# A change to a kernel

A Trainium2 kernel in raw Bass. Each change is traced through the code before it is run; then its result is given, and at the end why.

## The inputs

From the reference program:

~~~python
kernel_name = 'mk_early_fusion_d1_tok_img1024_r4_aae693'
~~~

The reference program's inputs, by name, type and shape:

~~~text
x: float32 [64, 3, 96, 96]
txt: float32 [64, 77, 256]
L0_tok_W: float32 [256, 768]
L0_tok_b: float32 [256]
L0_tok_cls_token: float32 [1, 1, 256]
L0_tok_pos_enc: float32 [1, 37, 256]
L0_attn_W_in: float32 [256, 1024]
L0_attn_conv_w: float32 [512, 4]
L0_attn_conv_b: float32 [512]
L0_attn_W_x: float32 [512, 48]
L0_attn_W_dt: float32 [16, 512]
L0_attn_b_dt: float32 [512]
L0_attn_A_log: float32 [512, 16]
L0_attn_D: float32 [512]
L0_attn_W_out: float32 [512, 256]
L0_ffn_index_b: int32 [512]
L0_ffn_index_t: int32 [512]
L0_ffn_sw1: float32 [128, 256]
L0_ffn_sb1: float32 [128]
L0_ffn_sw2: float32 [128, 256]
L0_ffn_sb2: float32 [128]
L0_ffn_sw3: float32 [256, 128]
L0_ffn_sb3: float32 [256]
L0_ffn_s_ln_g: float32 [128]
L0_ffn_s_ln_b: float32 [128]
L0_ffn_sg_w: float32 [1, 256]
L0_ffn_sg_b: float32 [1]
L0_ffn_eg_w: float32 [8, 256]
L0_ffn_eg_b: float32 [8]
L0_ffn_exp_bias: float32 [8]
L0_ffn_ew1: float32 [8, 128, 256]
L0_ffn_eb1: float32 [8, 128]
L0_ffn_ew2: float32 [8, 128, 256]
L0_ffn_eb2: float32 [8, 128]
L0_ffn_ew3: float32 [8, 256, 128]
L0_ffn_eb3: float32 [8, 256]
L0_ffn_sel_ln_g: float32 [128]
L0_ffn_sel_ln_b: float32 [128]
~~~

## The kernel

This version passes the check below. Parts that the changes do not touch are left out, as marked.

~~~python
from contextlib import ExitStack
import concourse.bass as bass
from concourse import mybir
ALU = mybir.AluOpType
ACT = mybir.ActivationFunctionType
AX = mybir.AxisListType
F32 = mybir.dt.float32
I32 = mybir.dt.int32
P = 128
EPS = 1e-5
BIG = 1e30
A_TOP = -1e-26
ON_POOL = (1, 4, 6, 9, 11, 13)
def fusion_kernel(nc, x_patches, txt_t, tok_w, tok_b, cls_t, pos_t, w_in, conv_w, conv_b, w_x, w_dt, b_dt,
                  a_log, d_skip, w_out, index_b, index_t, sw1, sb1, sw2, sb2, sw3, sb3, s_ln_g, s_ln_b,
                  gate_w, sg_b, eg_b, exp_bias, ew1, eb1, ew2, eb2, ew3, eb3, sel_ln_g, sel_ln_b, out):
    GROUPS, _, FK, IMG2 = x_patches.shape
    SEQ = 2
    IMG = IMG2 // SEQ
    TXT = txt_t.shape[-1]
    T = 1 + IMG + TXT
    TOK = SEQ * T
    DM = out.shape[2]
    DC = DM // P
    DI = d_skip.shape[0] * d_skip.shape[1]
    CH = DI // P
    NQ = 4
    DQ = P // NQ
# ... lines 29 to 33 left out
    TAPS = conv_w.shape[2]
    PAD = TAPS - 1
    R = w_dt.shape[0]
    H = sw3.shape[0]
    BATCH = GROUPS * SEQ
    ROWS = BATCH * T
    XRING, SLOTS, HRING = 8, 2, 4
    LEAD = 3
    M = index_b.shape[0] * index_b.shape[1]
    MT = M // P
    E = gate_w.shape[2] - 1
# ... lines 45 to 51 left out
    out_groups = out.rearrange("(g s) t d -> g t s d", s=SEQ)
    out_rows = out.rearrange("b t d -> (b t) d")
    with ExitStack() as whole:
        def sem(name):
            return whole.enter_context(nc.semaphore(name))
        def sb_in(stack, name, shape, dt=F32):
            return stack.enter_context(nc.sbuf_tensor(name, shape, dt))
        psum = whole.enter_context(nc.psum_tensor("psum", [P, 8, 512], F32))
# ... lines 60 to 70 left out
        with ExitStack() as ctx:
# ... lines 72 to 94 left out
            ident = sb("ident", [P, P])
# ... lines 96 to 135 left out
            ob = sb("ob", [P, SEQ, DM])
            e1 = sb("e1", [P, DC, E * H])
            e2 = sb("e2", [P, DC, E * H])
            e3 = sb("e3", [P, E, DM])
# ... lines 140 to 144 left out
            selb_e = sb("selb_e", [P, E, E])
# ... lines 146 to 155 left out
            hot = sb("hot", [P, MT, E])
# ... lines 157 to 164 left out
            eb1b = in_conv[:, 0:E * H]
            eb2b = in_conv[:, E * H:2 * E * H]
            eb3r = in_conv[0:E, 2 * E * H:2 * E * H + DM]
            eb3x = in_conv[0:E, 2 * E * H + DM:2 * E * H + 2 * DM]
            in_delta = delta4[:].rearrange("p h j c t -> p (h j c t)")
            a2 = in_delta[:, 0:2 * E * H].rearrange("p (m e h) -> p m e h", m=2, e=E)
# ... lines 171 to 173 left out
            at = in_u[:, 0:2 * E * H].rearrange("p (m e h) -> p m e h", m=2, e=E)
            xm = in_u[:, 2 * E * H:2 * E * H + MT * DM].rearrange("p (m d) -> p m d", m=MT)
            in_ring = xr[:].rearrange("p k j t -> p (k j t)")
            a1 = in_ring[:, 0:MT * E * H].rearrange("p (m e h) -> p m e h", m=MT, e=E)
# ... lines 178 to 180 left out
            xmt = cbc[:].rearrange("p a n t -> p (a n t)")[:, 0:DC * MT * P].rearrange("p (k m t) -> p k m t", k=DC, m=MT)
# ... lines 182 to 185 left out
            YB, AB, BB, CB = 4, 5, 6, 7
# ... lines 187 to 212 left out
            gw_in = sem("gw_in")
            ew_in = sem("ew_in")
            eb_in = sem("eb_in")
            pool_c = sem("pool_c")
# ... lines 217 to 223 left out
            xmt_ev = sem("xmt_ev")
            gate_mm = sem("gate_mm")
            gate_act = sem("gate_act")
            gate_step = sem("gate_step")
            hot_mm = sem("hot_mm")
            hot_ev = sem("hot_ev")
            h12_mm = sem("h12_mm")
            a_done = sem("a_done")
            at_done = sem("at_done")
            shared_done = sem("shared_done")
            gated_1 = sem("gated_1")
# ... lines 235 to 237 left out
            eb3_mm = sem("eb3_mm")
            eb3_done = sem("eb3_done")
# ... lines 240 to 246 left out
            GW = [(gw[:], gate_w), (gb[:, 0:1], sg_b.partition_broadcast(P)), (gb[:, 1:], eg_b.partition_broadcast(P)),
                  (xb[:], exp_bias.partition_broadcast(P)), (selg[:], sel_ln_g), (selb[:], sel_ln_b)]
            GW_IN = 16 * len(GW)
            EW = [(e1[:], ew1), (e2[:], ew2), (e3[:], ew3)]
            EW_IN = 16 * len(EW)
            EB = [(eb1b, eb1.partition_broadcast(P)), (eb2b, eb2.partition_broadcast(P)), (eb3r, eb3)]
            EB_IN = 16 * len(EB)
            GATE_STEPS = 17
# ... lines 255 to 304 left out
            x2t_ev = sem("x2t_ev")
# ... lines 306 to 318 left out
            o_done = sem("o_done")
            out_out = sem("out_out")
# ... lines 321 to 339 left out
            def runs(g):
                return not isinstance(g, int) or 0 <= g < GROUPS
            def over_steps(e, body, first=None, ready=None, last=None):
                turns = (GROUPS - 8) // HRING
                for i in range(-2, 3):
                    if i == -2 and first is not None:
                        first()
                    else:
                        body(i, i % HRING)
                    if i == -1 and ready is not None:
                        ready()
# ... lines 351 to 357 stand in the diff
            def product_done(e, i, k):
                if k in ON_POOL:
                    e.wait_ge(c_pool, N_POOL * i + ON_POOL.index(k) + 1)
                else:
                    e.wait_ge(c_dve, N_DVE * i + ON_DVE.index(k) + 1)
            with nc.Block() as block:
                @block.sync
                def _(sp):
                    def load_patches(g):
                        sp.dma_start(xp[:], x_patches[g]).then_inc(xp_in, 16)
                    def load_text(g, r):
                        for s in range(SEQ):
                            sp.dma_start(h0[:, r, :, s * T + 1 + IMG:(s + 1) * T], txt_t[g, :, :, s]).then_inc(txt_in, 16)
                    def keep_u(half):
                        rows = u_scratch[half].rearrange("j d x -> (j d) x")
                        sp.dma_start(rows, u[:, 2 * half:2 * half + 2].rearrange("p c t -> p (c t)")).then_inc(u_out_s[half], 16)
                    def delta_rows(half):
                        return delta_scratch[half].rearrange("j d (z t) -> (j d) z t", t=T)
                    def keep_delta(half):
                        sp.dma_start(delta_rows(half)[:, :, 1:],
                                     delta[:, 2 * half:2 * half + 2].rearrange("p c (s t) -> p (c s) t", s=SEQ)[:, :, 1:]
                                     ).then_inc(delta_out_s[half], 16)
                    def spread(scratch, dst, half, done):
                        rows = scratch[half].rearrange("j d x -> d j x")
                        for q in range(NQ):
                            sp.dma_start(dst[q * DQ:(q + 1) * DQ, half].rearrange("p j c t -> p j (c t)"),
                                         rows).then_inc(done[half], 16)
                    def spread_half(g, half):
                        need(sp, dbu_done, UNITS * (g - 1) + UNITS // 2 * (half + 1))
                        need(sp, exp_done, UNITS * (g - 1) + UNITS // 2 * (half + 1))
                        sp.wait_ge(u_out_s[half], 16 * (g + 1))
                        spread(u_scratch, u4, half, u_in)
                        sp.wait_ge(delta_out_s[half], 16 * (g + 2))
# ... lines 391 to 396 left out
                    def body(i, r):
                        p = (r + 1) % 2
                        if runs(i + 3):
                            sp.wait_ge(tok_mm, i + 3)
                            load_patches(i + 3)
                        if runs(i + 1):
                            sp.wait_ge(dbl_ev, i + 2)
                            sp.dma_start(bc_scratch[p], dbl[0:2 * NS, :]).then_inc(bc_out, 16)
                            sp.wait_ge(bc_out, 16 * (i + 2))
                            rows_out(bbc, p, 0, b_in)
                            rows_out(cbc, p, NS, c_in)
                            for half in range(2):
                                sp.wait_ge(delta_done, 2 * i + 3 + half)
                                keep_delta(half)
                            for half in range(2):
                                sp.wait_ge(u_done, 2 * i + 3 + half)
                                keep_u(half)
                            spread_half(i + 1, 0)
                        if runs(i + 3):
                            need(sp, h2_mm, i)
                            sp.wait_ge(cent_mm, i + 3)
                            load_text(i + 3, (r + 3) % HRING)
                        if runs(i - 3):
                            sp.wait_ge(o_done, i - 2)
                            sp.dma_start(out_groups[i - 3], ob[0:T]).then_inc(out_out, 16)
                        if runs(i - 1):
                            sp.wait_ge(h2_ev, i)
                            sp.dma_start(h2_groups[i - 1], h2[0:T, p]).then_inc(h2_out, 16)
# ... lines 425 to 427 left out
                    for dst, src in token_loads:
                        sp.dma_start(dst, src).then_inc(token_in, 16)
                    load_text(0, 0)
                    for dst, src in conv_loads:
                        sp.dma_start(dst, src).then_inc(conv_in, 16)
                    for dst, src in const_loads:
                        sp.dma_start(dst, src).then_inc(const_in, 16)
                    sp.dma_start(raw[:, 0], index_b).then_inc(idx_in, 16)
                    sp.dma_start(raw[:, 1], index_t).then_inc(idx_in, 16)
                    sp.wait_ge(const_pool, CONST_POOL)
                    for half in range(2):
                        sp.dma_start(delta_scratch[half].rearrange("j d x -> (j d) x"),
                                     delta[:, 2 * half:2 * half + 2].rearrange("p c t -> p (c t)")).then_inc(delta_out_s[half], 16)
                    def experts():
                        for dst, src in GW:
                            sp.dma_start(dst, src).then_inc(gw_in, 16)
                        for dst, src in EW:
                            sp.dma_start(dst, src).then_inc(ew_in, 16)
                    def expert_biases():
                        sp.wait_ge(conv_mm, 2 * GROUPS)
# ... lines 448 to 453 stand in the diff
                def _(pe):
                    def project(p, bank, at):
                        for c in range(2):
                            for k in range(DC):
                                mm = pe.matmul(bank[:, c], win[:, k, at + c * P:at + (c + 1) * P], xh[:, p, k],
                                               start=(k == 0), stop=(k == DC - 1))
                        return mm
                    def tokens(g):
                        pe.wait_ge(xp_in, 16 * (g + 1))
                        need(pe, xs_done, 2 * g)
                        for c in range(DC):
                            for k in range(FK):
                                mm = pe.matmul(tok_ps[:, c], tokw[:, k, c * P:(c + 1) * P], xp[:, k],
                                               start=(k == 0), stop=(k == FK - 1))
                        mm.then_inc(tok_mm, 1)
                    def center(g, r):
                        pe.wait_ge(img_done, g + 1)
                        pe.wait_ge(txt_in, 16 * SEQ * (g + 1))
                        for c in range(DC):
                            for k in range(DC):
                                mm = pe.matmul(pair(CB)[:, c], (cent_d if c == k else neg_mean)[:], h0[:, r, k],
                                               start=(k == 0), stop=(k == DC - 1))
                        mm.then_inc(cent_mm, 1)
                    def var(g):
                        pe.wait_ge(sq_done, g + 1)
                        for k in range(DC):
                            mm = pe.matmul(var_ps, mean_w[:], sq[:, k], start=(k == 0), stop=(k == DC - 1))
                        mm.then_inc(var_mm, 1)
                    def proj_x(g, p, half):
                        if half == 0:
                            pe.wait_ge(xh_done, g + 1)
                        elif runs(g - 4):
                            pe.wait_ge(x2t_ev, g - 3)
# ... lines 487 to 489 left out
                    def convolve(g, half):
# ... lines 491 to 493 left out
                        for c in range(2):
                            at = 2 * half + c
# ... lines 496 to 498 left out
                            mm = pe.matmul(pair(CB)[:, c], conv_d[:, at, TAPS], ones[:], start=False, stop=True)
                        mm.then_inc(conv_mm, 1)
                    def proj_z(g, p, half):
# ... lines 502 to 507 left out
                        project(p, pair(BB), (CH + 2 * half) * P).then_inc(z_mm, 1)
                    def proj_bcdt(g, p):
# ... lines 510 to 516 left out
                        for c in range(CH):
                            mm = pe.matmul(dbl_ps, wx[:, c], xs[:, p, c], start=(c == 0), stop=(c == CH - 1))
                        mm.then_inc(dbl_mm, 1)
                    def proj_delta(g):
# ... lines 521 to 527 left out
                        for half in range(2):
                            for c in range(2):
                                mm = pe.matmul(dt_bank(half)[:, c], wdt[32:33 + R, (2 * half + c) * P:(2 * half + c + 1) * P],
                                               dbl[32:33 + R, :], start=True, stop=True)
                            mm.then_inc(dt_mm, 1)
                        if isinstance(g, int) and g == 0:
                            fold_means()
                    def reduce_states(i, r, k):
# ... lines 536 to 542 left out
                        for j in range(J):
                            mm = pe.matmul(y_ps[j * DQ:(j + 1) * DQ], fold[:], xr[:, k % XRING, j],
                                           start=False, stop=(n == NI - 1))
                        mm.then_inc(red_mm, 1)
                    def out_proj(g, r):
                        pe.wait_ge(y_done, CH // 2 * (g + 1))
                        if runs(g - 2):
                            pe.wait_ge(o_done, g - 1)
                        else:
                            pe.wait_ge(delta_done, 2 * g + 5)
                        for s in range(SEQ):
# ... lines 554 to 556 left out
                            for c in range(CH):
                                mm = pe.matmul(h2_ps[:, s], y[:, r % 2, c, s * T:(s + 1) * T], wout[:, c],
                                               start=False, stop=(c == CH - 1))
                        mm.then_inc(h2_mm, 1)
                    def h2_turn(g):
                        pe.wait_ge(h2n_done, g + 1)
                        if runs(g + 3):
                            pe.wait_ge(delta_done, 2 * g + 8)
                        elif runs(g + 2):
                            pe.wait_ge(sz_done, 2 * GROUPS)
                        else:
                            pe.wait_ge(x2t_ev, g)
                        for k in range(DC):
                            for s in range(SEQ):
                                mm = pe.transpose(x2t_ps[:, k, s], h2n[0:T, s, k * P:(k + 1) * P], ident[0:T, 0:T])
                        mm.then_inc(x2t_mm, 1)
                    def ffn_in(g):
                        pe.wait_ge(x2t_ev, g + 1)
                        if runs(g + 1):
                            pe.wait_ge(h2_ev, g + 2)
                        else:
                            pe.wait_ge(o_done, g)
                        for s in range(SEQ):
                            for k in range(DC):
                                pe.matmul(f12_ps[:, s], x2t[:, k, s], w12[:, k], start=(k == 0), stop=False)
                            mm = pe.matmul(f12_ps[:, s], ones[0:1, 0:T], b12[0:1], start=False, stop=True)
                        mm.then_inc(f12_mm, 1)
                    def v_turn(g):
                        pe.wait_ge(vs_done, g + 1)
                        if runs(g + 4):
                            pe.wait_ge(delta_done, 2 * g + 9)
                        for s in range(SEQ):
                            mm = pe.transpose(vt_ps[:, s], vv[0:T, s], ident[0:T, 0:T])
                        mm.then_inc(vt_mm, 1)
                    def ffn_out(g, p):
                        if not isinstance(g, int) or g == 0:
                            pe.wait_ge(bias_in, 16 * 2 * SEQ)
                        pe.wait_ge(vt_ev, g + 1)
                        for s in range(SEQ):
                            pe.matmul(f3_ps[:, s], plus[0:T + 1], h2[0:T + 1, p, s], start=True, stop=False)
                            mm = pe.matmul(f3_ps[:, s], vt[:, s], w3[:], start=False, stop=True)
                        mm.then_inc(f3_mm, 1)
                    def body(i, r):
                        p = r % 2
                        for k in range(UNITS):
# ... lines 602 to 619 left out
                            if k == 6 and runs(i - 2):
                                h2_turn(i - 2)
# ... lines 622 to 625 left out
                            if k == 11 and runs(i - 2):
                                ffn_in(i - 2)
# ... lines 628 to 647 left out
                    def fold_means():
                        pe.wait_ge(const_in, CONST_IN)
                        pe.wait_ge(const_dve, CONST_DVE)
                        for o in range(DC):
                            for k in range(DC):
                                pe.matmul(psum[:, 0, o * 2 * H:(o + 1) * 2 * H], (cent_d if o == k else neg_mean)[:], w12[:, k],
                                          start=(k == 0), stop=(k == DC - 1))
# ... lines 655 to 675 stand in the diff
                        for k in range(DC):
# ... lines 677 to 723 stand in the diff
                        c, n, v = k // NI, k % NI, UNITS * i + k
                        if k == 0:
                            act.wait_ge(delta_in[0], 16 * NQ * (i + 1))
                        if k == UNITS // 2:
                            act.wait_ge(delta_in[1], 16 * NQ * (i + 1))
                        back = (k - SLOTS) % UNITS
# ... lines 730 to 734 left out
                        for j in range(J):
                            ins = nc.scalar.activation(slot(k)[:, j * TOK:(j + 1) * TOK], delta4[:, c // 2, j, c % 2], ACT.Exp,
                                                       scale=a_neg[:, c, j, n:n + 1])
                        ins.then_inc(exp_done, 1)
                    def center_out(g, p):
                        act.wait_ge(cent_mm, g + 1)
                        nc.scalar.activation(xh[:, p], pair(CB), ACT.Copy).then_inc(cent_done, 1)
                    def square(g):
                        nc.scalar.activation(sq[:], pair(CB), ACT.Square).then_inc(sq_done, 1)
                    def rstd_out(g):
# ... lines 745 to 747 left out
                        nc.scalar.activation(rstd_ps, lnv[:], ACT.Exp, scale=-0.5).then_inc(rstd_done, 1)
# ... lines 749 to 753 left out
                    def x_gate(g, half):
                        act.wait_ge(conv_mm, 2 * g + 1 + half)
                        need(act, delta_done, 2 * g)
                        nc.scalar.activation(x_tanh[:, 2 * half:2 * half + 2], pair(CB), ACT.Tanh).then_inc(xt_done, 1)
                    def z_gate(g, half):
                        act.wait_ge(z_mm, 2 * g + 1 + half)
                        nc.scalar.activation(z_tanh[:], pair(BB), ACT.Tanh).then_inc(zt_done, 1)
# ... lines 761 to 768 left out
                    def softplus_exp(g):
                        act.wait_ge(abs_done, 2 * g + 2)
                        nc.scalar.activation(soft[:], soft[:], ACT.Exp, scale=-1.0).then_inc(spe_done, 1)
# ... lines 772 to 779 left out
                    def ln2_rstd(g):
# ... lines 781 to 783 left out
                        nc.scalar.activation(rs2[0:T], lv2[0:T], ACT.Exp, scale=-0.5).then_inc(rs2_done, 1)
# ... lines 785 to 790 left out
                    def x2t_copy(g):
                        act.wait_ge(x2t_mm, g + 1)
                        nc.scalar.activation(x2t[:], x2t_ps, ACT.Copy).then_inc(x2t_ev, 1)
                    def ffn_tanh(g):
                        act.wait_ge(f12_mm, g + 1)
                        nc.scalar.activation(gate[0:T], f12_ps[:, :, 0:H], ACT.Tanh, scale=0.5).then_inc(th_done, 1)
                    def ln3_rstd(g):
                        act.wait_ge(mv3_done, g + 1)
                        nc.scalar.activation(lv3[0:T], mv3[0:T, :, 1], ACT.Ln, bias=eps[0:T, 0:1]).then_inc(lv3_done, 1)
                        act.wait_ge(lv3_done, g + 1)
                        nc.scalar.activation(rs3[0:T], lv3[0:T], ACT.Exp, scale=-0.5).then_inc(rs3_done, 1)
                    def v_scale(g):
                        act.wait_ge(rs3_done, g + 1)
                        for s in range(SEQ):
                            ins = nc.scalar.activation(vv[0:T, s], vv[0:T, s], ACT.Copy, scale=rs3[0:T, s:s + 1])
                        ins.then_inc(vs_done, 1)
                    def out_copy(g):
                        act.wait_ge(f3_mm, g + 1)
                        need(act, out_out, 16 * g)
                        nc.scalar.activation(ob[0:T], f3_ps, ACT.Copy).then_inc(o_done, 1)
                    def vt_copy(g):
                        act.wait_ge(vt_mm, g + 1)
                        nc.scalar.activation(vt[:], vt_ps, ACT.Copy).then_inc(vt_ev, 1)
                    def body(i, r):
                        p = r % 2
                        for k in range(UNITS):
# ... lines 817 to 853 left out
                            if k == 13 and runs(i - 2):
                                ffn_tanh(i - 2)
# ... lines 856 to 880 left out
                    over_steps(act, body, first, ready)
                    def expert_rstd(m):
                        act.wait_ge(lnm, 2 * m + 2)
                        nc.scalar.activation(mlv[:, m:m + 1], mmv[:, m, 1:2], ACT.Ln, bias=eps[:, 0:1]).then_inc(mlv_done, 1)
                        act.wait_ge(mlv_done, m + 1)
# ... lines 886 to 892 stand in the diff
                        for x in range(E):
                            ins = nc.scalar.activation(a1[:, m, x], a1[:, m, x], ACT.Identity,
                                                       bias=ebs[:, m, x:x + 1], scale=ers[:, m, x:x + 1])
                        ins.then_inc(zn_done, 1)
                    def zt_copy(m):
                        act.wait_ge(zt_mm, m + 1)
                        if m >= 2:
# ... lines 900 to 926 stand in the diff
                        v = UNITS * i + k
                        dve.wait_ge(exp_done, v + 1)
                        dve.wait_ge(dbu_done, v + 1)
                        x = xr[:, k % XRING].rearrange("p j t -> p (j t)")
                        nc.vector.tensor_tensor_scan(x if k in ON_POOL else slot(k), slot(k), x, 0.0,
                                                     ALU.mult, ALU.add).then_inc(scan_done, 1)
# ... lines 933 to 941 left out
                    def y_out(g, p, half):
                        dve.wait_ge(red_mm, UNITS * g + 2 * NI * (half + 1))
                        need(dve, h2_mm, g - 1)
                        nc.vector.tensor_tensor(y[:, p, 2 * half:2 * half + 2], pair(YB), sz[:, p, 2 * half:2 * half + 2],
                                                ALU.mult).then_inc(y_done, 1)
                    def image_tokens(g, r):
                        dve.wait_ge(tok_mm, g + 1)
                        nc.vector.tensor_tensor(
                            h0[:, r].rearrange("p c (s t) -> p c s t", s=SEQ)[:, :, :, 1:1 + IMG],
                            tok_ps.rearrange("p c (s t) -> p c s t", s=SEQ),
                            pos[:, :, 1:].unsqueeze(2).to_broadcast([P, DC, SEQ, IMG]), ALU.add).then_inc(img_done, 1)
# ... lines 953 to 957 left out
                    def x_silu(g, p, half):
                        dve.wait_ge(xt_done, 2 * g + 1 + half)
                        need(dve, red_mm, UNITS * (g - 2) + (2 * half + 1) * NI + 1)
                        nc.vector.scalar_tensor_tensor(out=xs[:, p, 2 * half:2 * half + 2], in0=x_tanh[:, 2 * half:2 * half + 2],
                                                       scalar=1.0, in1=pair(CB), op0=ALU.add, op1=ALU.mult).then_inc(xs_done, 1)
                    def z_silu(g, p, half):
                        dve.wait_ge(zt_done, 2 * g + 1 + half)
                        nc.vector.scalar_tensor_tensor(out=sz[:, p, 2 * half:2 * half + 2], in0=z_tanh[:], scalar=1.0,
                                                       in1=pair(BB), op0=ALU.add, op1=ALU.mult).then_inc(sz_done, 1)
                    def delta_out(g):
                        dve.wait_ge(spl_done, g + 1)
                        for half in range(2):
                            need(dve, u_done, 2 * g)
                            need(dve, delta_in[half], 16 * NQ * g)
                            nc.vector.scalar_tensor_tensor(out=delta[:, 2 * half:2 * half + 2], in0=dt_bank(half), scalar=0.0,
                                                           in1=soft[:, 2 * half:2 * half + 2], op0=ALU.max,
                                                           op1=ALU.add).then_inc(delta_done, 1)
# ... lines 975 to 988 left out
                    def ffn_gate(g):
                        dve.wait_ge(th_done, g + 1)
                        nc.vector.scalar_tensor_tensor(out=gate[0:T], in0=gate[0:T], scalar=1.0, in1=f12_ps[:, :, 0:H],
                                                       op0=ALU.add, op1=ALU.mult).then_inc(gate_done, 1)
                        dve.wait_ge(gate_done, g + 1)
                        need(dve, vt_mm, g)
                        nc.vector.scalar_tensor_tensor(out=vv[0:T], in0=gate[0:T], scalar=0.5, in1=f12_ps[:, :, H:],
                                                       op0=ALU.mult, op1=ALU.mult).then_inc(v_done, 1)
                    def ln3_stats(g):
                        dve.wait_ge(v_done, g + 1)
                        for s in range(SEQ):
                            ins = nc.vector.bn_stats(st3[0:T, s], vv[0:T, s])
                        ins.then_inc(st3_done, 1)
                    def ln3_ready(g):
                        dve.wait_ge(st3_done, g + 1)
                        need(dve, lv3_done, g)
                    def ln3_moments(g):
                        for s in range(SEQ):
                            ins = nc.vector.bn_aggr(mv3[0:T, s], st3[0:T, s])
                        ins.then_inc(mv3_done, 1)
# ... lines 1009 to 1077 left out
                    def first():
# ... lines 1079 to 1086 left out
                        for k in range(DC):
                            const(nc.vector.tensor_tensor(
                                h0[:, :, k].rearrange("p a (s t) -> p a s t", s=SEQ)[:, :, :, 0],
                                cls[:, k:k + 1].unsqueeze(2).to_broadcast([P, HRING, SEQ]),
                                pos[:, k, 0:1].unsqueeze(2).to_broadcast([P, HRING, SEQ]), ALU.add))
# ... lines 1092 to 1106 left out
                        const(nc.vector.tensor_tensor(fold[:], ident[:, 0:DQ], ident[:, DQ:2 * DQ], ALU.add))
                        for q in range(2, NQ):
                            dve.wait_ge(const_dve, done[0])
                            const(nc.vector.tensor_tensor(fold[:], fold[:], ident[:, q * DQ:(q + 1) * DQ], ALU.add))
                        const(nc.vector.tensor_scalar(gw3, w3[:], lng[:, 0:1], None, ALU.mult))
                        const(nc.vector.tensor_copy(lnb_row, lnb[:, 0:1].to_broadcast([P, P])))
                        const(nc.vector.tensor_scalar(cent_h, ident[:], -1.0 / H, None, ALU.add))
                        for c in range(CH):
                            const(nc.vector.tensor_scalar(skip_w[:, c], ident[:], dsk[:, c:c + 1], None, ALU.mult))
# ... lines 1116 to 1119 left out
                        assert done[0] == CONST_DVE
                        for half in range(2):
                            dve.wait_ge(delta_out_s[half], 16)
                    def means_out():
                        dve.wait_ge(const_pe, 1)
                        nc.vector.tensor_copy(w12[:], psum[:, 0, 0:2 * DM].rearrange("p (k h) -> p k h", k=DC)).then_inc(const_ev, 1)
# ... lines 1126 to 1134 stand in the diff
                        dve.wait_ge(lnm, 2 * m + 1)
                        nc.vector.bn_aggr(mmv[:, m], mst[:, m]).then_inc(lnm, 1)
                    def expert_rows(m):
                        dve.wait_ge(mrs_done, m + 1)
                        nc.vector.tensor_scalar(xm[:, m], hg[:, m], mmv[:, m, 0:1], mrs[:, m:m + 1],
                                                ALU.subtract, ALU.mult).then_inc(xm_done, 1)
# ... lines 1141 to 1146 left out
                    def choose(ins):
                        steps[0] += 1
                        ins.then_inc(gate_step, 1)
                        dve.wait_ge(gate_step, steps[0])
                    dve.wait_ge(gate_mm, MT)
                    dve.wait_ge(gw_in, GW_IN)
                    choose(nc.vector.tensor_tensor(sc[:], psum[:, CB, 0:MT * (1 + E)].rearrange("p (m e) -> p m e", m=MT),
                                                 gb[:].unsqueeze(1).to_broadcast([P, MT, 1 + E]), ALU.add))
                    dve.wait_ge(gate_act, 1)
                    choose(nc.vector.tensor_scalar(sc[:], sc[:], 1.0, None, ALU.add))
                    choose(nc.vector.reciprocal(sc[:], sc[:]))
                    choose(nc.vector.tensor_tensor(biased[:], sc[:, :, 1:], xb[:].unsqueeze(1).to_broadcast([P, MT, E]), ALU.add))
                    choose(nc.vector.tensor_reduce(best[:], biased[:], AX.X, ALU.max))
                    choose(nc.vector.tensor_tensor(hot[:], biased[:], best[:].unsqueeze(2).to_broadcast([P, MT, E]), ALU.is_equal))
                    dve.wait_ge(pool_c, 5)
                    choose(nc.vector.tensor_tensor(hot[:], hot[:], prio[:].unsqueeze(1).to_broadcast([P, MT, E]), ALU.mult))
                    choose(nc.vector.tensor_reduce(best[:], hot[:], AX.X, ALU.max))
                    choose(nc.vector.tensor_tensor(hot[:], hot[:], best[:].unsqueeze(2).to_broadcast([P, MT, E]), ALU.is_equal))
                    choose(nc.vector.tensor_tensor(biased[:], hot[:], sc[:, :, 1:], ALU.mult))
                    choose(nc.vector.tensor_reduce(two[:, :, 1:2], biased[:], AX.X, ALU.add))
                    choose(nc.vector.tensor_copy(two[:, :, 0:1], sc[:, :, 0:1]))
                    choose(nc.vector.tensor_reduce(best[:], two[:], AX.X, ALU.max))
                    choose(nc.vector.tensor_tensor(two[:], two[:], best[:].unsqueeze(2).to_broadcast([P, MT, 2]), ALU.subtract))
                    dve.wait_ge(gate_act, 2)
                    choose(nc.vector.tensor_reduce(best[:], wts[:], AX.X, ALU.add))
# ... lines 1172 to 1183 stand in the diff
                        nc.vector.scalar_tensor_tensor(out=a1[:, m], in0=at[:, m % 2], scalar=1.0, in1=a1[:, m],
                                                       op0=ALU.add, op1=ALU.mult).then_inc(gated_1, 1)
                        dve.wait_ge(gated_1, m + 1)
                        nc.vector.scalar_tensor_tensor(out=a1[:, m], in0=a1[:, m], scalar=0.5, in1=a2[:, m % 2],
                                                       op0=ALU.mult, op1=ALU.mult).then_inc(ev_done, 1)
                    def stats(m):
                        dve.wait_ge(ev_done, m + 1)
                        for x in range(E):
                            ins = nc.vector.bn_stats(est[:, m, x], a1[:, m, x])
# ... lines 1193 to 1197 left out
                        dve.wait_ge(est_step, 3 * m + 2)
                        nc.vector.tensor_scalar(eve[:, m], emv[:, m, :, 1], EPS, None, ALU.add).then_inc(est_step, 1)
                    def combine(m):
                        nc.vector.scalar_tensor_tensor(out=og[:, m], in0=og[:, m], scalar=wts[:, m, 0:1], in1=hg[:, m],
                                                       op0=ALU.mult, op1=ALU.add).then_inc(part_done, 1)
                        dve.wait_ge(part_done, m + 1)
# ... lines 1204 to 1221 stand in the diff
                        c, n, v = k // NI, k % NI, UNITS * i + k
                        if k == 0:
                            pool.wait_ge(b_in, 16 * NQ * (i + 1))
                            pool.wait_ge(u_in[0], 16 * NQ * (i + 1))
                        if k == UNITS // 2:
# ... lines 1227 to 1259 left out
                    nc.gpsimd.memset(ident[:], 0.0).then_inc(const_pool, 1)
                    nc.gpsimd.memset(mean_w[:], 1.0 / DM).then_inc(const_pool, 1)
# ... lines 1262 to 1269 left out
                    nc.gpsimd.tensor_copy(plus[0:T], ident[0:T, 0:T]).then_inc(const_pool, 1)
                    over_steps(pool, body)
                    nc.gpsimd.memset(half_neg[:], -0.5).then_inc(pool_c, 1)
                    nc.gpsimd.iota(prio_i[:], [[-1, E]], base=E, channel_multiplier=0).then_inc(pool_c, 1)
                    nc.gpsimd.memset(selb_e[:], 0.0).then_inc(pool_c, 1)
                    pool.wait_ge(pool_c, 3)
                    pool.wait_ge(gw_in, GW_IN)
                    nc.gpsimd.tensor_copy(selb_e[:].rearrange("p a b -> p (a b)")[:, 0:E * E:E + 1],
                                          selb[:].to_broadcast([P, E])).then_inc(pool_c, 1)
                    nc.gpsimd.tensor_copy(prio[:], prio_i[:]).then_inc(pool_c, 1)
                    pool.wait_ge(exp_done, UNITS * GROUPS)
                    pool.wait_ge(idx_step, IDX_STEPS)
                    pool.wait_ge(h2_out, 16 * GROUPS)
# ... lines 1283 to 1286 left out
                    pool.wait_ge(dbu_done, UNITS * GROUPS)
                    pool.wait_ge(out_out, 16 * GROUPS)
# ... lines 1289 to 1295 left out
                    nc.gpsimd.tensor_tensor(og, og, hg, ALU.subtract).then_inc(shared_done, 1)
                    def rstd_of(m):
# ... lines 1298 to 1300 left out
                        pool.wait_ge(gate_step, GATE_STEPS)
                        nc.gpsimd.tensor_tensor(ers[:, m], ers[:, m], hot[:, m], ALU.mult).then_inc(hot_rs, 1)
# ... lines 1303 to 1318 left out
def kernel(**inputs):
# ... lines 1320 to 1326 left out
    B, C, HW, _ = a["x"].shape
    PATCH, SEQ = 16, 2
    S = HW // PATCH
    G = B // SEQ
    DM = a["tok_W"].shape[0]
    R = a["attn_W_dt"].shape[0]
    E, H, _ = a["ffn_ew1"].shape
# ... lines 1334 to 1359 left out
    T = 1 + S * S + a["txt"].shape[1]
# ... lines 1361 to 1364 left out
~~~

## The check

Each version is built for the chip and then run in the instruction-level simulator with its race detector on. The run must end, and the outputs must be finite and agree with the reference within bounds. A version can fail by a data race, a semaphore race, a deadlock, NaN or inf, wrong values, a read of memory that it has not written, or a refusal by the build. The simulator fills memory that was never written with NaN and refuses most reads of bytes that still belong to an earlier tile.

## Change 1, to the kernel above

~~~diff
--- before.py
+++ after.py
@@ -351,7 +351,7 @@
                 with e.Fori(0, turns) as turn:
                     for j in range(HRING):
                         body(HRING * turn + 3 + j, (3 + j) % HRING)
-                for i in range(3 + HRING * turns, GROUPS + 3):
+                for i in range(3 + HRING * turns, GROUPS + 1):
                     body(i, i % HRING)
                     if i == GROUPS - 1 and last is not None:
                         last()
@@ -448,6 +448,9 @@
                         for dst, src in EB:
                             sp.dma_start(dst, src).then_inc(eb_in, 16)
                     over_steps(sp, body, None, experts, expert_biases)
+                    for g in (GROUPS - 2, GROUPS - 1):
+                        sp.wait_ge(o_done, g + 1)
+                        sp.dma_start(out_groups[g], ob[0:T]).then_inc(out_out, 16)
                     sp.wait_ge(h2_out, 16 * GROUPS)
                     sp.wait_ge(out_out, 16 * GROUPS)
                 @block.tensor
@@ -655,21 +658,13 @@
                         pe.matmul(psum[:, 1, 0:DM], cent_h, gw3, start=True, stop=True)
                         pe.matmul(psum[:, 1, DM:2 * DM], lnb_row, w3[:], start=True, stop=True).then_inc(const_pe, 1)
                     over_steps(pe, body, first)
-                    pe.wait_ge(gw_in, GW_IN)
-                    pe.wait_ge(ew_in, EW_IN)
-                    pe.wait_ge(pool_c, 4)
-                    pe.wait_ge(x2t_ev, GROUPS)
-                    for x in range(E):
-                        mm = pe.matmul(psum[0:E, BB, 0:DM], selb_e[:, x], e3[:, x], start=(x == 0), stop=(x == E - 1))
-                    mm.then_inc(eb3_mm, 1)
+                    ga, gz = GROUPS - 2, GROUPS - 1
                     def turn_rows(m):
                         pe.wait_ge(xm_done, m + 1)
-                        if m == 1:
-                            pe.wait_ge(o_done, GROUPS)
-                        if m >= 2:
-                            pe.wait_ge(xmt_ev, m - 1)
+                        if m >= 1:
+                            pe.wait_ge(xmt_ev, m)
                         for k in range(DC):
-                            mm = pe.transpose(psum[:, YB + m % 2, k * P:(k + 1) * P], xm[:, m, k * P:(k + 1) * P], ident[:])
+                            mm = pe.transpose(psum[:, YB, k * P:(k + 1) * P], xm[:, m, k * P:(k + 1) * P], ident[:])
                         mm.then_inc(xmt_mm, 1)
                     def gates(m):
                         pe.wait_ge(xmt_ev, m + 1)
@@ -677,47 +672,74 @@
                             mm = pe.matmul(psum[:, CB, m * (1 + E):(m + 1) * (1 + E)], xmt[:, k, m], gw[:, k],
                                            start=(k == 0), stop=(k == DC - 1))
                         mm.then_inc(gate_mm, 1)
-                    def hidden(m):
-                        for j, w in ((0, e1), (1, e2)):
-                            if m >= 1:
-                                pe.wait_ge(a_done, 2 * m - 1 + j)
-                            for half in range(2):
-                                for k in range(DC):
-                                    mm = pe.matmul(psum[:, 2 * j + half, :], xmt[:, k, m], w[:, k, half * 512:(half + 1) * 512],
-                                                   start=(k == 0), stop=(k == DC - 1))
-                            mm.then_inc(h12_mm, 1)
-                    def out_of(m):
+                    def hidden(m, j):
+                        if m >= 1:
+                            pe.wait_ge(a_done, 2 * m - 1 + j)
+                        for half in range(2):
+                            for k in range(DC):
+                                mm = pe.matmul(psum[:, 2 * j + half, :], xmt[:, k, m],
+                                               (e1, e2)[j][:, k, half * 512:(half + 1) * 512],
+                                               start=(k == 0), stop=(k == DC - 1))
+                        mm.then_inc(h12_mm, 1)
+                    def turn_hot():
+                        pe.wait_ge(gate_step, GATE_STEPS)
+                        for m in range(MT):
+                            mm = pe.transpose(psum[0:E, CB, m * P:(m + 1) * P], hot[:, m], ident[:])
+                        mm.then_inc(hot_mm, 1)
+                    def bias_rows():
+                        pe.wait_ge(pool_c, 4)
+                        pe.wait_ge(x2t_ev, GROUPS)
+                        for x in range(E):
+                            mm = pe.matmul(psum[0:E, BB, 0:DM], selb_e[:, x], e3[:, x], start=(x == 0), stop=(x == E - 1))
+                        mm.then_inc(eb3_mm, 1)
+                    def turn_out(m):
                         pe.wait_ge(zn_done, m + 1)
                         if m >= 1:
                             pe.wait_ge(zt_ev, m)
+                        else:
+                            pe.wait_ge(o_done, GROUPS)
                         for x in range(E):
                             mm = pe.transpose(psum[:, 4 + x // 4, (x % 4) * P:(x % 4 + 1) * P], a1[:, m, x], ident[:])
                         mm.then_inc(zt_mm, 1)
+                    def expert_out(m):
                         if m >= 1:
                             pe.wait_ge(res_done, m)
                         else:
                             pe.wait_ge(eb3_done, 1)
+                            pe.wait_ge(hot_ev, 1)
                         pe.matmul(psum[:, 6, 0:DM], hot_t[:, m], eb3x, start=True, stop=False)
                         pe.wait_ge(zt_ev, m + 1)
                         for x in range(E):
                             mm = pe.matmul(psum[:, 6, 0:DM], zt[:, m % 2, x], e3[:, x], start=False, stop=(x == E - 1))
                         mm.then_inc(e3_mm, 1)
+                    v_turn(ga)
+                    ffn_out(ga, ga % 2)
+                    pe.wait_ge(gw_in, GW_IN)
+                    pe.wait_ge(ew_in, EW_IN)
                     turn_rows(0)
                     for m in range(1, MT):
                         turn_rows(m)
                         gates(m - 1)
                     gates(MT - 1)
-                    hidden(0)
-                    pe.wait_ge(gate_step, GATE_STEPS)
-                    for m in range(MT):
-                        mm = pe.transpose(psum[0:E, CB, m * P:(m + 1) * P], hot[:, m], ident[:])
-                    mm.then_inc(hot_mm, 1)
-                    hidden(1)
-                    pe.wait_ge(hot_ev, 1)
-                    for m in range(MT):
-                        if m + 2 < MT:
-                            hidden(m + 2)
-                        out_of(m)
+                    h2_turn(gz)
+                    hidden(0, 0)
+                    ffn_in(gz)
+                    hidden(0, 1)
+                    turn_hot()
+                    bias_rows()
+                    hidden(1, 0)
+                    v_turn(gz)
+                    hidden(1, 1)
+                    ffn_out(gz, gz % 2)
+                    hidden(2, 0)
+                    hidden(2, 1)
+                    turn_out(0)
+                    hidden(3, 0)
+                    hidden(3, 1)
+                    for m in range(1, MT):
+                        turn_out(m)
+                        expert_out(m - 1)
+                    expert_out(MT - 1)
                 @block.scalar
                 def _(act):
                     def exps(i, p, k):
@@ -886,7 +908,7 @@
                         nc.scalar.activation(mrs[:, m:m + 1], mlv[:, m:m + 1], ACT.Exp, scale=-0.5).then_inc(mrs_done, 1)
                     def rows_copy(m):
                         act.wait_ge(xmt_mm, m + 1)
-                        nc.scalar.activation(xmt[:, :, m], psum[:, YB + m % 2, 0:DC * P].rearrange("p (k t) -> p k t", k=DC),
+                        nc.scalar.activation(xmt[:, :, m], psum[:, YB, 0:DC * P].rearrange("p (k t) -> p k t", k=DC),
                                              ACT.Copy).then_inc(xmt_ev, 1)
                     def affine(m):
                         act.wait_ge(hot_rs, 4 * m + 4)
@@ -900,27 +922,44 @@
                             act.wait_ge(e3_mm, m - 1)
                         nc.scalar.activation(zt[:, m % 2].rearrange("p (a e) t -> p a (e t)", a=2), psum[:, 4:6, :],
                                              ACT.Copy, scale=selg[:, 0:1]).then_inc(zt_ev, 1)
+                    def gate_tanh(m):
+                        act.wait_ge(a_done, 2 * m + 1)
+                        if m >= 2:
+                            act.wait_ge(gated_1, m - 1)
+                        nc.scalar.activation(at[:, m % 2], a1[:, m], ACT.Tanh, scale=0.5).then_inc(at_done, 1)
+                    ga, gz = GROUPS - 2, GROUPS - 1
+                    ln3_rstd(ga)
+                    v_scale(ga)
+                    vt_copy(ga)
+                    out_copy(ga)
                     expert_rstd(0)
                     for m in range(1, MT):
                         expert_rstd(m)
                         rows_copy(m - 1)
                     rows_copy(MT - 1)
+                    x2t_copy(gz)
                     act.wait_ge(gate_step, 1)
                     nc.scalar.activation(sc[:], sc[:], ACT.Exp, scale=-1.0).then_inc(gate_act, 1)
                     act.wait_ge(gate_step, GATE_STEPS - 3)
                     nc.scalar.activation(wts[:], two[:], ACT.Exp).then_inc(gate_act, 1)
+                    ffn_tanh(gz)
+                    gate_tanh(0)
                     act.wait_ge(hot_mm, 1)
                     nc.scalar.activation(hot_t.rearrange("p m t -> p (m t)"), psum[0:E, CB, :], ACT.Copy).then_inc(hot_ev, 1)
-                    for m in range(MT):
-                        act.wait_ge(a_done, 2 * m + 1)
-                        if m >= 2:
-                            act.wait_ge(gated_1, m - 1)
-                        nc.scalar.activation(at[:, m % 2], a1[:, m], ACT.Tanh, scale=0.5).then_inc(at_done, 1)
-                        if m >= 1:
-                            affine(m - 1)
-                            zt_copy(m - 1)
-                    affine(MT - 1)
-                    zt_copy(MT - 1)
+                    ln3_rstd(gz)
+                    v_scale(gz)
+                    vt_copy(gz)
+                    gate_tanh(1)
+                    out_copy(gz)
+                    affine(0)
+                    gate_tanh(2)
+                    zt_copy(0)
+                    affine(1)
+                    gate_tanh(3)
+                    for m in range(1, MT):
+                        zt_copy(m)
+                        if m + 1 < MT:
+                            affine(m + 1)
                 @block.vector
                 def _(dve):
                     def scan(i, k):
@@ -1126,9 +1165,6 @@
                         nc.vector.tensor_copy(w3[:], psum[:, 1, 0:DM]).then_inc(const_ev, 1)
                         nc.vector.tensor_tensor(b3[:], psum[:, 1, DM:2 * DM], b3[:], ALU.add).then_inc(const_ev, 1)
                     over_steps(dve, body, first)
-                    dve.wait_ge(eb_in, EB_IN)
-                    dve.wait_ge(eb3_mm, 1)
-                    nc.vector.tensor_tensor(eb3x, psum[0:E, BB, 0:DM], eb3r, ALU.add).then_inc(eb3_done, 1)
                     def expert_stats(m):
                         dve.wait_ge(hg_in[m], 16)
                         nc.vector.bn_stats(mst[:, m], hg[:, m]).then_inc(lnm, 1)
@@ -1172,12 +1208,11 @@
                     choose(nc.vector.reciprocal(best[:], best[:]))
                     choose(nc.vector.tensor_tensor(wts[:], wts[:], best[:].unsqueeze(2).to_broadcast([P, MT, 2]), ALU.mult))
                     assert steps[0] == GATE_STEPS
-                    def bias_in_of(m):
-                        for j, (a, b) in enumerate(((a1[:, m], eb1b), (a2[:, m % 2], eb2b))):
-                            dve.wait_ge(h12_mm, 2 * m + j + 1)
-                            nc.vector.tensor_tensor(a.rearrange("p (c e) h -> p c (e h)", c=2),
-                                                    psum[:, 2 * j:2 * j + 2, :],
-                                                    b.rearrange("p (c n) -> p c n", c=2), ALU.add).then_inc(a_done, 1)
+                    def bias_of(m, j):
+                        a, b = ((a1[:, m], eb1b), (a2[:, m % 2], eb2b))[j]
+                        dve.wait_ge(h12_mm, 2 * m + j + 1)
+                        nc.vector.tensor_tensor(a.rearrange("p (c e) h -> p c (e h)", c=2), psum[:, 2 * j:2 * j + 2, :],
+                                                b.rearrange("p (c n) -> p c n", c=2), ALU.add).then_inc(a_done, 1)
                     def gated(m):
                         dve.wait_ge(at_done, m + 1)
                         dve.wait_ge(a_done, 2 * m + 2)
@@ -1204,18 +1239,26 @@
                         dve.wait_ge(e3_mm, m + 1)
                         nc.vector.scalar_tensor_tensor(out=res[:, m], in0=psum[:, 6, 0:DM], scalar=wts[:, m, 1:2], in1=og[:, m],
                                                        op0=ALU.mult, op1=ALU.add).then_inc(res_done, 1)
-                    bias_in_of(0)
+                    gz = GROUPS - 1
+                    dve.wait_ge(eb_in, EB_IN)
+                    bias_of(0, 0)
+                    ffn_gate(gz)
+                    ln3_stats(gz)
+                    ln3_ready(gz)
+                    ln3_moments(gz)
+                    bias_of(0, 1)
+                    dve.wait_ge(eb3_mm, 1)
+                    nc.vector.tensor_tensor(eb3x, psum[0:E, BB, 0:DM], eb3r, ALU.add).then_inc(eb3_done, 1)
                     gated(0)
                     stats(0)
-                    dve.wait_ge(shared_done, 1)
                     for m in range(1, MT):
-                        bias_in_of(m)
+                        bias_of(m, 0)
+                        bias_of(m, 1)
                         gated(m)
                         stats(m)
-                        if m >= 2:
-                            combine(m - 2)
-                    combine(MT - 2)
-                    combine(MT - 1)
+                    dve.wait_ge(shared_done, 1)
+                    for m in range(MT):
+                        combine(m)
                 @block.gpsimd
                 def _(pool):
                     def dbu(i, p, k):
~~~

### Trace

1. The hunks, in order.
   - `over_steps`: the unrolled tail ends at i = GROUPS instead of GROUPS+2, for every engine.
   - sync: after the loop, two stores of `ob` to `out_groups` for GROUPS-2 and GROUPS-1, on `o_done` and `out_out`.
   - tensor: the bias rows (bank BB=6) move later; `turn_rows` uses only YB=4; `hidden` is split by j (banks 0-3); `out_of` becomes `turn_out` (banks 4, 5) and `expert_out` (bank 6); `v_turn`, `ffn_out`, `h2_turn` and `ffn_in` calls for ga, gz are woven in.
   - scalar: `rows_copy` reads YB only; `gate_tanh` is split out; the FFN tail for ga, gz is woven in.
   - vector: the eb3 add moves; `bias_of(m, j)` replaces `bias_in_of`; the FFN tail of gz is inserted; `shared_done` and all `combine` calls come last.

2. What do the dropped trips i = G+1 and G+2 contain (G = GROUPS)? Printed calls use `h2_turn(i - 2)`, `ffn_in(i - 2)` and `ffn_tanh(i - 2)`; sync stores `out_groups[i - 3]`. At i = G these serve ga = G-2 and out G-3. So h2_turn, ffn_in and ffn_tanh of gz = G-1 are lost and re-added, and sync loses G-2 and G-1, both re-added. `h2_groups[i - 1]` at i = G already stores gz. `last` fires at i = G-1, which is kept. The calls of `v_turn`, `ffn_out`, the second LayerNorm and `ln3_moments` are in omitted lines. The re-added set is consistent with v_turn/ffn_out at i-3, `ln3_moments` at i-2 and h2n at i-1; the omitted lines decide this and no printed line contradicts it.

3. Sync. At i = G it waits `o_done` >= G-2 and stores G-3, then waits `h2_ev` >= G and stores h2. After the loop it waits G-1, stores, waits G, stores. ACT's `out_copy(gz)` has `need(act, out_out, 16 * g)` = 16(G-1), so the ga store has landed before `ob` is overwritten. Only one store of `ob` is outstanding at a time, so `out_out` counts are unambiguous, and 16G is reached.

4. Head of PE and ACT. PE: `v_turn(ga)` waits `vs_done` G-1; ACT's `ln3_rstd(ga)` and `v_scale(ga)` supply it from `mv3_done` G-1. PE `ffn_out(ga)` waits `vt_ev` G-1, from `vt_copy(ga)`; then ACT `out_copy(ga)`. No wait here refers to the expert stage. h2 slot: sync uses `p = (r + 1) % 2` for group i-1, which is group parity, matching `ga % 2` and `gz % 2`.

5. Banks. The definitions of `x2t_ps`, `f12_ps`, `vt_ps`, `f3_ps` are omitted, but the waits locate them. Old `psum[0:E, BB, ...]` waited `x2t_ev`, GROUPS, placing x2t in BB. Old `turn_rows(1)` into bank 5 waited `o_done`, GROUPS, placing f3 in AB. `ffn_in` waiting `o_done`/`h2_ev` puts f12 with f3 and h2; `v_turn` waiting `delta_done` 2g+9 (half 0) puts vt with them too, since `out_proj` likewise waits half 0 at 2g+5.

6. Does a row turn still share bank 5 with the live FFN? `turn_rows` and `rows_copy` both now name YB alone, and turn m waits `xmt_ev` >= m: m=1 waits 1, m=3 waits 3. Bank 4's former y data was read before h2 of gz was made, and xm comes from h2 gathered after `h2_out` 16G. Bank 5 is next written by expert work in `turn_out(0)`, behind `o_done` GROUPS. That closes it; bank 4 is also free there, since `gates(3)` waited `xmt_ev` 4.

7. Bank 6: `h2_turn(gz)` takes the else wait `x2t_ev` >= G-1, so x2t(ga) is read. `bias_rows` waits `x2t_ev` GROUPS. `expert_out(0)` waits `eb3_done`; later trips wait `res_done` m. Bank 7: gates write it, `sc` reads it at gate step 1, `turn_hot` waits step 17, ACT reads after `hot_mm`. No FFN piece was located there. The collisions of which the Trainium skill's PSUM page warns (two engines in one bank and quadrant) are fenced in each case.

8. Bank 5 over the tail: `ffn_in(gz)` waits `o_done` G-1; `v_turn(gz)` waits `vs_done` G, which follows `ffn_gate(gz)` reading f12; `ffn_out(gz)` waits `vt_ev` G. Ordered.

9. Banks 0-3: DVE increments `a_done` in order (0,0)=1, (0,1)=2, (1,0)=3, (1,1)=4 and so on. `hidden(1,0)` waits 1, `hidden(1,1)` 2, `hidden(2,0)` 3, `hidden(3,1)` 6. Each is the read of the same pair by the previous m. `h12_mm` counts 2m+j+1 match PE order, as the hidden calls remain in (m, j) order.

10. First possible cycle: the gating. PE completes four gates before `h2_turn(gz)`. DVE's choose chain needs `gate_mm` 4, `gate_act` and `pool_c` 5. ACT performs `x2t_copy(gz)` before its gate Exp; PE's `h2_turn(gz)` needs `h2n_done` G and `x2t_ev` G-1 only. So ACT proceeds. PE `hidden(0,0)`, `ffn_in(gz)` (x2t_ev G, o_done G-1), `hidden(0,1)`, then `turn_hot` waits step 17, which DVE reaches without them.

11. DVE then: `bias_of(0,0)` needs `eb_in` and `h12_mm` 1; `ffn_gate(gz)` needs `th_done` G, from ACT after `f12_mm`, and `vt_mm` G-1, from `v_turn(ga)`. ACT `gate_tanh(0)` needs `a_done` 1, already given, and hot copy needs `hot_mm`. `ln3_rstd(gz)` needs DVE moments, which precede `bias_of(0,1)`. `ln3_ready(gz)` needs `lv3_done` G-1, already given. PE `v_turn(gz)` follows `hidden(1,0)` (a_done 1). No circle.

12. Does `out_copy(gz)` stand after something that needs it? Pool waits `out_out` 16G before its subtraction, and `affine(0)` needs `hot_rs` 4 from Pool. ACT issues `out_copy(gz)` before `affine(0)`. It needs `f3_mm` G; PE reaches `ffn_out(gz)` after `hidden(1,1)` with a_done 2. Before it, `gate_tanh(1)` needs a_done 3, from `hidden(1,0)` and DVE after `gated(0)`, whose at_done 1 is given. Closed.

13. Middle trip: PE does `hidden(2,0)` (3), `hidden(2,1)` (4), then `turn_out(0)` needing `affine(0)`. ACT `gate_tanh(2)` needs a_done 5 and `gated_1` 1; `zt_copy(0)` needs `zt_mm` 1. `affine(1)` needs hot_rs 8, from DVE stats(1). `gate_tanh(3)` needs a_done 7 from `hidden(3,0)`, which waits 5. DVE reaches `a_done` 5 with at_done 2 and `a_done` 7 with at_done 3.

14. Last trips: `turn_out(1)` needs zn 2 and zt_ev 1; `expert_out(0)`; ACT `zt_copy(1)`, `affine(2)`, `zt_copy(2)` needs `e3_mm` 1, given. `expert_out(1)` needs `res_done` 1: DVE's `combine(0)` comes after stats(3), which needs `gate_tanh(3)`, issued before any of these. `affine(3)` follows `zt_copy(2)`; `turn_out(3)` needs zn 4; `zt_copy(3)` needs e3_mm 2. The last `expert_out(3)` needs res 3 and zt_ev 4. It ends.

15. SBUF overlap. `xm`, `at`, `a1`, `a2` and `xmt` lie in u4, xr, delta4 and cbc, scan-stage buffers finished before gz's h2. FFN uses x2t, gate, vv, vt and h2 instead. `x2t_copy(gz)` follows `h2_turn(gz)`, behind `ffn_in(ga)` on PE, whose matmuls complete in program order per the Trainium skill's TensorE page. `ffn_tanh(gz)` rewrites gate after ACT waited on `mv3_done` for ga. The views of `hot_t`, `zt`, `hg`, `og` are partly omitted; `hot_t` is the one written during gz's FFN, and its location is not shown. `zt` comes after `out_copy(gz)`.

16. `combine` delayed: it only reads `og`, `hg`, `wts` and bank 6 per `e3_mm`; `shared_done` precedes it. Its sums are unchanged. `gated` still orders at and a1 by `at_done` and `gated_1`.

17. No fault emerged. The riskiest access is `turn_out(0)` into bank 5 beside gz's FFN, closed by `pe.wait_ge(o_done, GROUPS)`. The remaining doubt is the omitted body schedules of the second LayerNorm and the ln3 moments, where a missed piece would hang. A pass is expected.

Verdict before the run: it passes the check (chance of passing: 82 in 100).

### Result

The version passed the check.

## Why change 1 passed

A near version produced NaN or inf:

~~~text
NonfiniteError: dt.float32@sc_set:[[36, 128], [1, 36]]_acted has 2 nonfinite elements, 0.043402777777777776%
~~~

From that version to this one:

~~~diff
--- before.py
+++ after.py
@@ -909,5 +909,5 @@
                     def rows_copy(m):
                         act.wait_ge(xmt_mm, m + 1)
-                        nc.scalar.activation(xmt[:, :, m], psum[:, YB + m % 2, 0:DC * P].rearrange("p (k t) -> p k t", k=DC),
+                        nc.scalar.activation(xmt[:, :, m], psum[:, YB, 0:DC * P].rearrange("p (k t) -> p k t", k=DC),
                                              ACT.Copy).then_inc(xmt_ev, 1)
                     def affine(m):
~~~

`turn_rows` transposes every row block into one bank, `psum[:, YB, k * P:(k + 1) * P]`. The place most easily broken was the matching reader on the scalar engine. `rows_copy` now reads `psum[:, YB, 0:DC * P]`, the same bank. `pe.wait_ge(xmt_ev, m)` keeps the next transpose from overwriting it before it is read.

The near version differs in that one line: it reads `YB + m % 2`. PE still writes bank 4 only, so for m = 1 and m = 3 the copy takes bank 5, which likely holds FFN data left by group GROUPS-2. `xmt_mm` is satisfied, so nothing hangs; the rows are simply wrong. `gates` multiplies them, and the message names `sc` after an activation, [128, 36]. Its 2 bad elements of 4608 are 0.0434%. Likely `ACT.Exp` with `scale=-1.0` overflowed on gate values from wrong rows; the message does not say which rows.

The deciding rule comes from the code: a semaphore orders the copy after the transpose, but producer and consumer must also name the same bank. The FFN waits close the rest: `o_done` GROUPS before `turn_out(0)`, `x2t_ev` GROUPS before `bias_rows`.

The trace in hindsight. The forecast was right. Step 6 decided it: writer and reader both name YB, which is the point the near version breaks, and `xmt_ev` m fences the reuse. Step 13 is false in "hot_rs 8, from DVE stats(1)": the printed increment is on Pool, `nc.gpsimd.tensor_tensor(ers[:, m], ...).then_inc(hot_rs, 1)`; DVE only feeds it, as step 12's "from Pool" has it. The conclusion of no cycle stands. Step 16 is false in "it only reads": `combine` also writes, with `out=og[:, m]` and `out=res[:, m]`; both writes come after `shared_done`, and its sums are unchanged as the step says.

Steps 2, 5, 7, 8 and 15 rest partly on left-out lines: the body schedules, the PSUM views of the FFN, and the SBUF view of `hot_t`. The pass settles in the simulator that no FFN piece was lost and no wait circles; a chip was not run.

To carry over. When a change folds a double-buffered PSUM target into one bank, check that every consumer indexes the same bank as the producer, as well as that a wait fences the reuse; a satisfied semaphore does not show that the right bank is read.
